# A change to a kernel

A Trainium2 kernel in raw Bass. Each change is traced through the code before it is run; then its result is given, and at the end why.

## The inputs

From the reference program:

~~~python
kernel_name = 'mk_flamingo_gated_d1_seqx_r2_16b317'
~~~

The reference program's inputs, by name, type and shape:

~~~text
x: float32 [16, 256, 1024]
ctx_1024: float32 [16, 256, 512]
mask_Bx1x2048_ff1: float32 [16, 1, 1024]
mask_Bx1x1024_ff1: float32 [16, 1, 512]
g_xattn: float32 [1]
g_ffn: float32 [1]
L0_xattn_wq: float32 [256, 256]
L0_xattn_bq: float32 [256]
L0_xattn_wk: float32 [256, 256]
L0_xattn_bk: float32 [256]
L0_xattn_wv: float32 [256, 256]
L0_xattn_bv: float32 [256]
L0_xattn_wo: float32 [256, 256]
L0_xattn_bo: float32 [256]
L0_xattn_gamma: float32 [256]
L0_xattn_beta: float32 [256]
L0_ffn_w1: float32 [1024, 1024]
L0_ffn_w3: float32 [1024, 1024]
L0_ffn_w2: float32 [1024, 1024]
L0_ffn_wr: float32 [8, 1024]
~~~

## The kernel

This version passes the check below. Parts that the changes do not touch are left out, as marked.

~~~python
from contextlib import ExitStack
import concourse.bass as bass
from concourse import mybir
ALU = mybir.AluOpType
ACT = mybir.ActivationFunctionType
AX = mybir.AxisListType
F32 = mybir.dt.float32
F16 = mybir.dt.float16
I32 = mybir.dt.int32
U32 = mybir.dt.uint32
RMAX = bass.bass_isa.ReduceOp.max
P = 128
NB = 16
S = 256
T = 1024
TC = 512
HD = 32
NE = 8
CH = S // P
TT = T // P
CT = TC // P
PAIRS = NB // 2
TOK = 2 * S
FT = T // P
KT = TOK // P
GROUPS = FT + 2 * KT
STAGES = 15
EPS = 1e-5
SCORE = 1.0 / float(S // 8 ** 0.5)
XS = 1024.0
MS = 8.0
SMALL = 16 * 15
W1_MAX = 1
W1_TR = range(3, 7)
W3_MAX = (0, 1)
W3_TR = range(2, 6)
ROUTER = 6
H1S = 2.0 ** -21
H2S = 2.0 ** -26
def build(nc, a, out):
    ctx = ExitStack()
    def sb(name, shape, dt=F32):
        return ctx.enter_context(nc.sbuf_tensor(name, shape, dt))
    def sem(name):
        return ctx.enter_context(nc.semaphore(name))
    def need(eng, s, count):
        if isinstance(count, int) and count <= 0:
            return
        eng.wait_ge(s, count)
    with ctx:
# ... lines 51 to 53 left out
        w1f, w3f = (w[:, :, :, :].rearrange("p k a t -> p (k a t)").bitcast(F32) for w in (w1b, w3b))
        w1n, w3n = (w.rearrange("p (k f c) -> p k f c", k=FT, f=FT) for w in (w1f, w3f))
# ... lines 56 to 100 left out
        mv2 = sb("mv2", [P, 2, 2])
        mvc = sb("mvc", [P, 8, 2])
        co = sb("co", [P, 4, 2])
        co2 = sb("co2", [P, 4, 2])
        coc = sb("coc", [P, 5, 8])
        dg = sb("dg", [P, CH, HD])
        dr = sb("dr", [P, 3, CH])
        gcol = sb("gcol", [P, 2, CH])
        tg = sb("tg", [P, 2])
        wmx = sb("wmx", [P, FT])
        sc = sb("sc", [P, 3, 4])
        fs = sb("fs", [P, 4])
        lg = sb("lg", [P, KT, 2 * NE])
        lgs = sb("lgs", [P, KT, NE])
        top = sb("top", [P, KT, 8])
        topi = sb("topi", [P, KT, 8], U32)
        topf = sb("topf", [P, KT, 2])
        spare = sb("spare", [P, 1])
        gd = sb("gd", [P, 4, KT])
# ... lines 120 to 124 left out
        wrs = x_hi[0:NE, 0].rearrange("p c t -> p (c t)").bitcast(F32)
        out8 = x_lo[0:NE, 0].rearrange("p c t -> p (c t)").bitcast(F32)
        bank = [ctx.enter_context(nc.psum_tensor(f"bank{n}", [P, 512], F32)) for n in range(8)]
        att = bank[0:4]
        fbk = bank[4:6]
        rbk, abk = bank[6], bank[7]
        wbk = bank[4:8]
        x_in = [sem(f"x_in{b}") for b in range(2)]
        out_done = [sem(f"out_done{b}") for b in range(2)]
        names = """y_in mrow_in w1_in w3_in small_in
            ident_set s_zero sc_zero w_part w_max w_all w_clamp w_bits w_scale w_tr w_hi w_lo wr_tr wr_hi wr_lo
            ws_stat ws_mv ws_var ws_rstd ws_coef ws_norm ws_tr ws_copy
            mask_tr mask_copy mask_sq tg_set gcol_set bias_set fs_part fs_set
            mcur_set ln1_stat ln1_mv ln1_var ln1_rstd ln1_coef xs_ready xhi_ready xlo_ready mtmp_step xpre_ready
            qk_mm qk_evac q_ready sc_mm sm_copy sm_max sm_sub sm_exp sm_sum sm_rec s_ready
            t1_mm t1_evac mt_mm mt_hi mt_lo cb_mm cb_evac
            ub_part ub_ready e_mm e_xt u_ready u_stat cn_mv cn_var cn_rstd cn_mask cn_coef v_ready
            f_mm x2_ready ln2_stat ln2_mv ln2_var ln2_rstd ln2_coef xs2_ready g_mm xt_hi_set xt_lo_set
            z_mm th_ready z_used h_hi h_lo acc_mm acc_ready
# ... lines 144 to 146 left out
        sm = {n: sem(n) for n in names}
# ... lines 148 to 159 left out
        def _(sp):
            def load_x(j):
                for b in range(2):
                    need(sp, out_done[b], 16 * j)
                    need(sp, sm["xs2_ready"], 2 * j + b - 1)
                    sp.dma_start(xa[b], xd[2 * j + b]).then_inc(x_in[b], 16)
            def load_y(q):
                need(sp, sm["qk_mm"], CT * q)
                sp.dma_start(ya[:, :, :], yd[q]).then_inc(sm["y_in"], 16)
            def load_mask(q):
                need(sp, sm["xpre_ready"], q)
                sp.dma_start(mrow[:, :], a["mask"][q, 0, :].partition_broadcast(P)).then_inc(sm["mrow_in"], 16)
            def store(j):
                for b in range(2):
                    q = 2 * j + b
                    need(sp, sm["x2_ready"], 4 * q + 4)
                    sp.dma_start(od[q], xa[b]).then_inc(out_done[b], 16)
            def pair(j, last=False):
                load_x(j)
                for q in (2 * j + 1,) if last else (2 * j + 1, 2 * j + 2):
                    load_y(q)
                    load_mask(q)
                store(j)
            load_x(0)
            for q in (0, 1, 2):
                load_y(q)
                load_mask(q)
            store(0)
            with sp.Fori(0, PAIRS - 2) as i:
                pair(i + 1)
            pair(PAIRS - 1, last=True)
            for b in range(2):
                sp.wait_ge(out_done[b], 16 * PAIRS)
            sp.wait_ge(sm["g_mm"], 4 * NB)
            sp.dma_start(w2st, a["w2"].rearrange("(f p) d -> p f d", p=P)).then_inc(sm["w2_in"], 16)
            sp.dma_start(wrs, out[0, 0:NE, :]).then_inc(sm["row_in"], 16)
            sp.wait_ge(sm["fin_ready"], 2)
            sp.dma_start(out[0, 0:NE, :], out8).then_inc(sm["fin_out"], 16)
            sp.wait_ge(sm["fin_out"], 16)
        @block.gpsimd
        def _(pool):
            pool.memset(ident[:, :], 0.0)
            pool.memset(nhalf[:, :], -0.5)
            pool.memset(minus[:, :], -1.0)
            pool.memset(sc[:, :, :], 0.0).then_inc(sm["sc_zero"], 1)
            pool.memset(sblk[:, :, :, :], 0.0)
            pool.memset(acc[:, :, :], 0.0).then_inc(sm["acc_ready"], 1)
            pool.memset(bv_b[:, :, :], 1.0)
            pool.iota(iot[:, :], pattern=[[1, NE]], base=0, channel_multiplier=0,
                      allow_small_or_imprecise_dtypes=True).then_inc(sm["s_zero"], 1)
            pool.wait_ge(sm["s_zero"], 1)
            pool.affine_select(out=ident[:, :], in_=ident[:, :], compare_op=ALU.not_equal, fill=1.0,
                               base=0, pattern=[[-1, P]], channel_multiplier=1).then_inc(sm["ident_set"], 1)
            def coefs(q, mvt, cot, n, eps, scale, what, used, mask=None):
# ... lines 214 to 229 left out
                pool.tensor_tensor(cot[:, 3, 0:n], cot[:, 1, 0:n], cot[:, 2, 0:n], ALU.mult).then_inc(s_coef, 1)
            def largest(n, k):
                pool.wait_ge(sm["w_max"], n + 1)
                pool.partition_all_reduce(sc[:, k, 1:2], sc[:, k, 0:1], P, RMAX).then_inc(sm["w_all"], 1)
            def ln1(q):
                coefs(q, mv, co, CH, EPS, XS, "ln1", (sm["xs_ready"], q))
            def attention(j, s):
                b, q = s % 2, 2 * j + s % 2
                if s in (0, 1):
                    ln1(q)
                if s in (2, 3):
                    pool.wait_ge(sm["xhi_ready"], q + 1)
                    pool.tensor_tensor(x_lo[:, b], xs[b], x_hi[:, b], ALU.subtract).then_inc(sm["xlo_ready"], 1)
                if s in (4, 5):
                    for n in range(4):
                        c, h = n // 2, slice(TC * (n % 2), TC * (n % 2) + TC)
                        if n == 0:
                            pool.wait_ge(sm["mrow_in"], 16 * (q + 1))
                            pool.wait_ge(sm["gcol_set"], 1)
                            need(pool, sm["xpre_ready"], q)
                        else:
                            pool.wait_ge(sm["mtmp_step"], 7 * q + 2 * n)
                        pool.tensor_tensor(mtmp[:, :], mrow[:, h], gcol[:, 1, c:c + 1].broadcast_to([P, TC]), ALU.mult)\
                            .then_inc(sm["mtmp_step"], 1)
                        pool.wait_ge(sm["mtmp_step"], 7 * q + 2 * n + 1)
                        pool.tensor_tensor(xa[b][:, c, h], xa[b][:, c, h], mtmp[:, :], ALU.add)\
                            .then_inc(sm["mtmp_step" if n < 3 else "xpre_ready"], 1)
                if s in (7, 8):
                    b, q = s - 7, 2 * j + s - 7
                    coefs(q, mvc, coc, TT, EPS * XS * XS, 1.0, "cn", (sm["v_ready"], TT * q), m1c[:, b, :])
                if s in (10, 11):
                    q = 2 * j + s - 10
                    coefs(q, mv2, co2, CH, EPS, XS, "ln2", (sm["xs2_ready"], q))
            ln1(0)
            ln1(1)
            coefs(0, mvc, coc, 8, EPS, 1.0, "ws", None)
            largest(0, 2)
            for s in range(2, STAGES):
                if s == 4:
                    largest(1, 0)
                attention(0, s)
            for s in range(STAGES):
                attention(1, s)
                if s == 0:
                    largest(2, 1)
            with pool.Fori(0, PAIRS - 2) as i:
                for s in range(STAGES):
                    attention(i + 2, s)
        @block.tensor
        def _(pe):
            def prepare():
                pe.wait_ge(sm["ident_set"], 1)
                pe.wait_ge(sm["small_in"], SMALL)
                pe.transpose(fbk[0][:, 0:P], msk, ident[:, :])
                pe.transpose(fbk[0][:, P:P + NB * CT], mskc, ident[0:NB * CT, 0:NB * CT])
                pe.transpose(fbk[0][:, 2 * P:2 * P + 6], vrow, ident[0:6, 0:6]).then_inc(sm["mask_tr"], 1)
                for d in range(FT):
                    last = pe.transpose(fbk[1][:, NE * d:NE * d + NE], wrs[:, P * d:P * d + P], ident[0:NE, 0:NE])
                last.then_inc(sm["wr_tr"], 1)
                pe.wait_ge(sm["ws_norm"], 8)
                for n in range(3):
                    for r in range(4):
                        w, o, c = (r // 2, r % 2, n) if n < 2 else (3, r % 2, r // 2)
                        last = pe.transpose(att[n][:, P * r:P * r + P], ws[:, 2 * w + o, P * c:P * c + P], ident[:, :])
                    last.then_inc(sm["ws_tr"], 1)
                pe.wait_ge(sm["ws_copy"], 3)
            def weight(i):
                src, n = (w1n, w3n)[i // 16], i % 16
                if i == 0:
                    pe.wait_ge(sm["mask_copy"], 1)
                    pe.wait_ge(sm["wr_lo"], 1)
                if n == 0:
                    pe.wait_ge(sm[("w1_in", "w3_in")[i // 16]], 16 * FT)
                need(pe, sm["w_lo"], i - 3 if i < 16 else i - 1)
                bk = wbk[i % 4] if i < 16 else wbk[2 + i % 2]
                for r in range(4):
                    last = pe.transpose(bk[:, P * r:P * r + P], src[:, n // 2, 4 * (n % 2) + r, :], ident[:, :])
                last.then_inc(sm["w_tr"], 1)
            def project(q, b, t):
                if t == 0:
                    pe.wait_ge(sm["y_in"], 16 * (q + 1))
                if b == 0:
                    need(pe, sm["xt_lo_set"], 4 * q - 3 + t)
                elif t == 2:
                    pe.wait_ge(sm["sm_copy"], q)
                for c in range(CH):
                    mm = pe.matmul(att[t][:, :], ya[:, c, P * t:P * t + P], wqk[:, c, :],
                                   start=c == 0, stop=c == CH - 1)
                mm.then_inc(sm["qk_mm"], 1)
            def scores(q, b):
                pe.wait_ge(sm["q_ready"], CT * (q + 1))
                for g in range(CH):
                    for t in range(CT):
                        mm = pe.matmul(att[2][:, P * g:P * g + P], qk[b][:, t, P * g:P * g + P],
                                       qk[b][:, t, S + P * g:S + P * g + P], start=t == 0, stop=t == CT - 1)
                mm.then_inc(sm["sc_mm"], 1)
            def out_times_scores(q, b):
                pe.wait_ge(sm["s_ready"], q + 1)
                if b == 1:
                    pe.wait_ge(sm["cb_evac"], q)
                for g in range(CH):
                    mm = pe.matmul(att[3][:, S * g:S * g + S], sblk[:, b, g, :], wo_t[:, g, :], start=True, stop=True)
                mm.then_inc(sm["t1_mm"], 1)
            def times_value(q, b):
                pe.wait_ge(sm["t1_evac"], q + 1)
                need(pe, *((sm["sm_copy"], q + 2) if b == 0 else (sm["mt_lo"], q)))
                for c in range(CH):
                    for g in range(CH):
                        mm = pe.matmul(att[2][:, S * c:S * c + S], wv_n[:, g, P * c:P * c + P], t1[:, g, :],
                                       start=g == 0, stop=g == CH - 1)
                mm.then_inc(sm["mt_mm"], 1)
                for g in range(CH):
                    mm = pe.matmul(att[3][:, 0:S], bv_b[:, g, :], t1[:, g, :], start=g == 0, stop=g == CH - 1)
                mm.then_inc(sm["cb_mm"], 1)
            def long_product(q, b, t):
                if t == 0:
                    pe.wait_ge(sm["xlo_ready"], q + 1)
                    pe.wait_ge(sm["mt_lo"], q + 1)
                if t >= 4 or b == 1:
                    need(pe, sm["u_ready"], TT * q + t - 3)
                elif t == 3:
                    pe.wait_ge(sm["cb_evac"], q + 2)
                bk = att[t % 4]
                for c in range(CH):
                    pe.transpose(bk[:, P * c:P * c + P], xs[b][:, c, P * t:P * t + P], ident[:, :])
                n = 0
                for c in range(CH):
                    for left, right in ((x_hi, m_hi), (x_hi, m_lo), (x_lo, m_hi)):
                        mm = pe.matmul(bk[:, S:2 * S], left[:, b, c, P * t:P * t + P], right[:, b, c, :],
                                       start=n == 0, stop=n == 5)
                        n += 1
                mm.then_inc(sm["e_mm"], 1)
            def attention_back(q, b, n):
                pe.wait_ge(sm["v_ready"], TT * q + 4 * (n % 2) + 4)
                if b == 1:
                    need(pe, sm["x2_ready"], 4 * q + n - 3)
                else:
                    need(pe, sm["u_ready"], TT * (q + 1) + 5 + n)
                for r in range(4):
                    mm = pe.transpose(att[n][:, P * r:P * r + P],
                                      u[b][:, 4 * (n % 2) + r, P * (n // 2):P * (n // 2) + P], ident[:, :])
                mm.then_inc(sm["f_mm"], 1)
            def tokens_transposed(q, b, n):
# ... lines 373 to 381 left out
                mm.then_inc(sm["g_mm"], 1)
            def attention(j, s, d):
                b = s % 2
                if s in (0, 2) and d % 2 == 0:
                    project(2 * j + s // 2, s // 2, d // 2)
                elif s in (1, 3) and d == 0:
                    scores(2 * j + s // 2, s // 2)
                elif s in (3, 4) and d == 4:
                    out_times_scores(2 * j + s - 3, s - 3)
                elif (s, d) in ((4, 0), (5, 2)):
                    times_value(2 * j + s - 4, s - 4)
                elif s in (7, 8):
                    b = s - 7
                    long_product(2 * j + b, b, d)
                elif s in (10, 11) and d % 2 == 0:
                    attention_back(2 * j + b, b, d // 2)
                elif s in (13, 14) and d % 2 == 0:
                    b = s - 13
                    tokens_transposed(2 * j + b, b, d // 2)
            def ffn(j, g, d):
                if g == GROUPS:
                    j, g = j + 1, 0
                bk = fbk[g % 2]
                if d == 0 and g == 0:
                    need(pe, sm["z_used"], GROUPS * j - 1)
                if d == 0 and g > 1:
                    need(pe, sm["z_used"], GROUPS * j + g - 1)
                if g < FT:
                    if g == 0 and d == 0:
                        pe.wait_ge(sm["xt_lo_set"], 8 * (j + 1))
                    f = slice(P * g, P * g + P)
                    parts = ((w1_hi[:, d, f], xt_hi[:, d, :]), (w1_hi[:, d, f], xt_lo[:, d, :]),
                             (w1_lo[:, d, f], xt_hi[:, d, :]))
                else:
                    if g == FT:
                        pe.wait_ge(sm["h_lo"], GROUPS * j + d + 1)
                    k, f = (g - FT) // 2, slice(TOK * (g % 2), TOK * (g % 2) + TOK)
                    tok = slice(P * k, P * k + P)
                    parts = ((h1_hi[:, d, tok], w3_hi[:, d, f]), (h1_hi[:, d, tok], w3_lo[:, d, f]),
                             (h1_lo[:, d, tok], w3_hi[:, d, f]))
                for n, (left, right) in enumerate(parts):
                    mm = pe.matmul(bk[:, :], left, right, start=d == 0 and n == 0, stop=d == FT - 1 and n == 2)
                if d == FT - 1:
                    mm.then_inc(sm["z_mm"], 1)
            def router(j):
                for k in range(KT):
                    for d in range(FT):
                        for n, x in enumerate((xt_hi, xt_lo)):
                            mm = pe.matmul(rbk[:, 16 * k:16 * k + 16], x[:, d, P * k:P * k + P], wr_t[:, d, :],
                                           start=d == 0 and n == 0, stop=d == FT - 1 and n == 1)
                mm.then_inc(sm["rt_mm"], 1)
# ... lines 433 to 445 left out
            def value_out(n):
                k, h = n // 2, n % 2
                if n == 0:
                    pe.wait_ge(sm["w2_in"], 16)
                need(pe, sm["w2_copy"], n - 3)
                for r in range(4):
                    mm = pe.transpose(att[n % 4][:, P * r:P * r + P], w2st[:, 4 * h + r, P * k:P * k + P], ident[:, :])
                mm.then_inc(sm["w2_tr"], 1)
            def group(j, g, ja=None, w3=False):
                for d in range(FT):
                    if w3 and g in W3_TR and d % 4 == 0:
                        for i in (0, 1):
                            weight(16 + 4 * (g - W3_TR[0]) + d // 2 + i)
                    if ja is not None:
                        attention(ja, g - 1, d)
                    ffn(j, g, d)
                if g == ROUTER:
                    if w3:
                        pe.wait_ge(sm["w_lo"], 32)
                    router(j)
                if FT < g <= GROUPS:
                    gated_sum(j, g - 1)
            def result(ks):
                for h in range(2):
                    for k in ks:
                        mm = pe.matmul(att[h][0:NE, :], acs[:, k, :], w2t[:, k, 512 * h:512 * h + 512],
                                       start=k == 0, stop=k == FT - 1)
                    if k == FT - 1:
                        mm.then_inc(sm["fin_mm"], 1)
            prepare()
            for s in range(STAGES):
                for d in range(FT):
                    attention(0, s, d)
                if s in W1_TR:
                    for i in range(4):
                        weight(4 * (s - W1_TR[0]) + i)
            pe.wait_ge(sm["w_lo"], 16)
            group(0, 0)
            for g in range(1, GROUPS + 1):
                group(0, g, 1, w3=True)
            with pe.Fori(0, PAIRS - 2) as i:
                for g in range(1, GROUPS + 1):
                    group(i + 1, g, i + 2)
            for g in range(1, GROUPS):
                group(PAIRS - 1, g)
                if g >= FT:
                    value_out(2 * (g - FT))
# ... lines 493 to 500 left out
        def _(act):
            def normed(q, b, c_, s_coef, s_done):
                act.wait_ge(s_coef, q + 1)
                for c in range(CH):
                    ins = act.activation(xs[b][:, c, :], xa[b][:, c, :], ACT.Identity,
                                         bias=c_[:, 3, c:c + 1], scale=c_[:, 2, c:c + 1])
                ins.then_inc(s_done, 1)
# ... lines 508 to 512 left out
                       (bo_b[:, :], a["bo"].partition_broadcast(P)),
                       (vrow[0:2, :], a["bv"].rearrange("(c p) -> c p", p=P)),
                       (vrow[2:4, :], a["gamma"].rearrange("(c p) -> c p", p=P)),
                       (vrow[4:6, :], a["beta"].rearrange("(c p) -> c p", p=P)),
                       (graw[:, 0:1], a["g_xattn"].partition_broadcast(P)),
                       (graw[:, 1:2], a["g_ffn"].partition_broadcast(P))]
            assert SMALL == 16 * len(smalls)
            for dst, src in smalls:
                act.dma_start(dst, src).then_inc(sm["small_in"], 16)
            for w, dst in (("w1", w1n), ("w3", w3n)):
                for k in range(FT):
                    act.dma_start(dst[:, k], a[w].rearrange("(f p) (k c) -> k p f c", p=P, c=P)[k])\
                        .then_inc(sm[w + "_in"], 16)
            for b in range(2):
                normed(b, b, co, sm["ln1_coef"], sm["xs_ready"])
            act.wait_ge(sm["small_in"], SMALL)
            act.activation(tg[:, :], graw, ACT.Tanh).then_inc(sm["tg_set"], 1)
            act.wait_ge(sm["ws_coef"], 1)
            for n in range(8):
                dst = wv_n[:, n - 4, :] if n in (4, 5) else ws[:, n, :]
                act.activation(dst, wn[:, n, :], ACT.Identity, bias=coc[:, 3, n:n + 1], scale=coc[:, 2, n:n + 1])\
                    .then_inc(sm["ws_norm"], 1)
            for n in range(3):
                act.wait_ge(sm["ws_tr"], n + 1)
                dst = wqk[:, n, :] if n < 2 else wo_t[:, :, :]
                src = att[n][:, :] if n < 2 else att[n][:, :].rearrange("p (c n) -> p c n", c=CH)
                act.activation(dst, src, ACT.Copy).then_inc(sm["ws_copy"], 1)
            act.wait_ge(sm["w_scale"], 1)
            act.wait_ge(sm["wr_tr"], 1)
            act.activation(wr_t[:, :, 0:NE], fbk[1][:, 0:FT * NE].rearrange("p (d n) -> p d n", d=FT), ACT.Copy,
                           scale=sc[:, 2, 2:3]).then_inc(sm["wr_hi"], 1)
            def weight(i):
                dst, n, k = (w1_hi, w3_hi)[i // 16], i % 16, i // 16
                if n == 0:
                    act.wait_ge(sm["w_scale"], 2 + k)
                act.wait_ge(sm["w_tr"], 2 * (i // 2) + 2)
                bk = wbk[i % 4] if i < 16 else wbk[2 + i % 2]
                act.activation(dst[:, n // 2, 512 * (n % 2):512 * (n % 2) + 512], bk[:, :], ACT.Copy,
                               scale=sc[:, k, 2:3]).then_inc(sm["w_hi"], 1)
            def attention(j, s):
                b, q = s % 2, 2 * j + s % 2
                if s in (0, 1) and not (isinstance(j, int) and j == 0):
                    normed(q, b, co, sm["ln1_coef"], sm["xs_ready"])
                if s in (0, 2):
                    b, q = s // 2, 2 * j + s // 2
                    for t in range(CT):
                        act.wait_ge(sm["qk_evac"], CT * q + t + 1)
                        act.activation(qk[b][:, t, 0:S], qk[b][:, t, 0:S], ACT.Copy, scale=mcc[:, b, t:t + 1])\
                            .then_inc(sm["q_ready"], 1)
                if s in (1, 3):
                    q = 2 * j + s // 2
                    act.wait_ge(sm["sm_sub"], q + 1)
                    act.activation(dg[:, :, :], dg[:, :, :], ACT.Exp, scale=SCORE).then_inc(sm["sm_exp"], 1)
                if s in (4, 5):
                    b, q = s - 4, 2 * j + s - 4
                    act.wait_ge(sm["mt_mm"], q + 1)
                    act.activation(m_hi[:, b], att[2][:, :].rearrange("p (c n) -> p c n", c=CH), ACT.Copy, scale=MS)\
                        .then_inc(sm["mt_hi"], 1)
                    act.wait_ge(sm["cb_mm"], q + 1)
                    act.activation(cb[:, b, :], att[3][:, 0:S], ACT.Copy, scale=XS).then_inc(sm["cb_evac"], 1)
                if s in (3, 4):
                    q = 2 * j + s - 3
                    act.wait_ge(sm["t1_mm"], q + 1)
                    act.activation(t1[:, :, :], att[3][:, :].rearrange("p (c n) -> p c n", c=CH), ACT.Copy)\
                        .then_inc(sm["t1_evac"], 1)
                if s in (4, 5):
                    for t in range(TT):
                        ins = act.activation(u[b][:, t, :], bo_b[:, :], ACT.Copy, scale=m1c[:, b, t:t + 1])
                    ins.then_inc(sm["ub_part"], 1)
                if s in (8, 9):
                    b, q = s - 8, 2 * j + s - 8
                    act.wait_ge(sm["cn_coef"], q + 1)
                    for t in range(TT):
                        act.activation(u[b][:, t, :], u[b][:, t, :], ACT.Identity, bias=coc[:, 3, t:t + 1],
                                       scale=coc[:, 2, t:t + 1]).then_inc(sm["v_ready"], 1)
                if s in (11, 12):
                    normed(2 * j + s - 11, s - 11, co2, sm["ln2_coef"], sm["xs2_ready"])
                if s in (13, 14):
                    b, q = s - 13, 2 * j + s - 13
                    for n in range(4):
                        act.wait_ge(sm["g_mm"], 4 * q + n + 1)
                        act.activation(xt_hi[:, 2 * n:2 * n + 2, S * b:S * b + S],
                                       att[n][:, :].rearrange("p (t n) -> p t n", t=2), ACT.Copy)\
                            .then_inc(sm["xt_hi_set"], 1)
            def ffn(j, g):
                first = g % GROUPS < FT
                act.wait_ge(sm["z_mm"], GROUPS * j + g + 1)
                act.activation(act_t[:, g % 2, :], fbk[g % 2][:, :], ACT.Tanh,
                               scale=fs[:, 0:1] if first else fs[:, 1:2]).then_inc(sm["th_ready"], 1)
                if FT + 2 <= g < GROUPS:
                    act.wait_ge(sm["acc_mm"], 8 * j + g - FT - 1)
                act.wait_ge(sm["z_used"], GROUPS * j + g + 1)
                act.activation(h1_hi[:, g % GROUPS, :] if first else h2_hi[:, g % 2, :], act_t[:, g % 2, :], ACT.Copy,
                               scale=H1S if first else H2S).then_inc(sm["h_hi"], 1)
            def gates(j):
                act.wait_ge(sm["rt_gap"], j + 1)
                act.activation(gd[:, 1, :], gd[:, 0, :], ACT.Exp, scale=fs[:, 2:3]).then_inc(sm["rt_exp"], 1)
            def group(j, g, ja=None, w3=False):
                split = w3 and g in W3_TR
                if split:
                    for i in (0, 1):
                        weight(16 + 4 * (g - W3_TR[0]) + i)
                if ja is not None:
                    attention(ja, g - 1)
                if split:
                    for i in (2, 3):
                        weight(16 + 4 * (g - W3_TR[0]) + i)
                if w3 and g == FT:
                    act.wait_ge(sm["fs_set"], 2)
                ffn(j, g)
                if g == ROUTER + 1:
                    gates(j)
            for s in range(STAGES):
                attention(0, s)
                if s in W1_TR:
                    for i in range(4):
                        weight(4 * (s - W1_TR[0]) + i)
            act.wait_ge(sm["fs_set"], 1)
            group(0, 0)
            for g in range(1, GROUPS + 1):
                group(0, g, 1, w3=True)
            with act.Fori(0, PAIRS - 2) as i:
                for g in range(1, GROUPS + 1):
                    group(i + 1, g, i + 2)
            for g in range(1, GROUPS):
                group(PAIRS - 1, g)
                if g >= FT:
                    for n in (2 * (g - FT), 2 * (g - FT) + 1):
                        act.wait_ge(sm["w2_tr"], n + 1)
                        at = slice(512 * (n % 2), 512 * (n % 2) + 512)
                        act.activation(w2t[:, n // 2, at], att[n % 4][:, :], ACT.Copy).then_inc(sm["w2_copy"], 1)
        @block.vector
        def _(dve):
            def carry():
                dve.memset(spare[:, :], 0.0)
            def scale_of(n, k, src, parts, axes=AX.X):
                dve.tensor_reduce(sc[0:parts, k, 0:1], src, axes, ALU.max,
                                  apply_absolute_value=True).then_inc(sm["w_max"], 1)
                dve.wait_ge(sm["w_all"], n + 1)
                dve.tensor_scalar(sc[:, k, 0:1], sc[:, k, 1:2], 1e-30, None, ALU.max).then_inc(sm["w_clamp"], 1)
                dve.wait_ge(sm["w_clamp"], n + 1)
                si = sc[:, k, :].bitcast(I32)
                dve.tensor_scalar(si[:, 0:1], si[:, 0:1], 0x7F800000, None, ALU.bitwise_and)\
                    .then_inc(sm["w_bits"], 1)
                dve.wait_ge(sm["w_bits"], n + 1)
                dve.tensor_scalar(si[:, 2:3], si[:, 0:1], -1.0, float(268 << 23), ALU.mult, ALU.add)
                dve.tensor_scalar(si[:, 3:4], si[:, 0:1], -float(14 << 23), None, ALU.add)\
                    .then_inc(sm["w_scale"], 1)
                dve.wait_ge(sm["w_scale"], n + 1)
            def prepare():
                dve.wait_ge(sm["small_in"], SMALL)
                for n in range(8):
                    ins = dve.bn_stats(bst2[:, n, :], wn[:, n, :])
                ins.then_inc(sm["ws_stat"], 1)
                dve.wait_ge(sm["ws_stat"], 1)
                for n in range(8):
                    ins = dve.bn_aggr(mvc[:, n, :], bst2[:, n, :])
                ins.then_inc(sm["ws_mv"], 1)
                dve.wait_ge(sm["mask_tr"], 1)
                dve.tensor_copy(vcol, fbk[0][:, 2 * P:2 * P + 6])
                dve.tensor_copy(mtab[:, :, 0:16], fbk[0][:, 0:P].rearrange("p (j n) -> p j n", j=PAIRS))
                dve.tensor_copy(mtab[:, :, 48:56], fbk[0][:, P:P + 64].rearrange("p (j n) -> p j n", j=PAIRS))\
                    .then_inc(sm["mask_copy"], 1)
                dve.wait_ge(sm["mask_copy"], 1)
                dve.tensor_tensor(mtab[:, :, 16:32], mtab[:, :, 0:16], mtab[:, :, 0:16], ALU.mult)
                dve.tensor_tensor(mtab[:, :, 48:56], mtab[:, :, 48:56], mtab[:, :, 48:56], ALU.mult)\
                    .then_inc(sm["mask_sq"], 1)
                dve.wait_ge(sm["mask_sq"], 1)
                dve.tensor_scalar(mtab[:, :, 32:48], mtab[:, :, 16:32], 1.0 / MS, None, ALU.mult)\
                    .then_inc(sm["mask_sq"], 1)
                dve.wait_ge(sm["mask_sq"], 2)
                dve.wait_ge(sm["tg_set"], 1)
                dve.tensor_scalar(gcol[:, :, :], vcol[:, 2:6].rearrange("p (a c) -> p a c", a=2), tg[:, 0:1], None, ALU.mult).then_inc(sm["gcol_set"], 1)
                dve.tensor_scalar(bo_b[:, :], bo_b[:, :], XS, None, ALU.mult)
                dve.wait_ge(sm["s_zero"], 1)
                for g in range(CH):
                    ins = dve.tensor_scalar(bv_b[:, g, :], bv_b[:, g, :], vcol[:, g:g + 1], None, ALU.mult)
                ins.then_inc(sm["bias_set"], 1)
                dve.wait_ge(sm["bias_set"], 1)
                dve.wait_ge(sm["sc_zero"], 1)
                scale_of(0, 2, wrs, NE)
                dve.wait_ge(sm["wr_hi"], 1)
                dve.scalar_tensor_tensor(out=wr_t[:, :, NE:2 * NE],
                                         in0=fbk[1][:, 0:FT * NE].rearrange("p (d n) -> p d n", d=FT), scalar=sc[:, 2, 2:3], in1=wr_t[:, :, 0:NE], op0=ALU.mult, op1=ALU.subtract)\
                    .then_inc(sm["wr_lo"], 1)
            def w3_part(i):
                half = slice(4 * i, 4 * i + 4)
                if i == 0:
                    dve.wait_ge(sm["w3_in"], 16 * FT)
                dve.tensor_reduce(wmx[:, half], w3n[:, half], AX.XY, ALU.max, apply_absolute_value=True)\
                    .then_inc(sm["w_part"], 1)
                if i == 1:
                    dve.wait_ge(sm["w_part"], 2)
                    scale_of(2, 1, wmx[:, :], P)
            def weight(i):
                (hi, lo), n, k = ((w1_hi, w1_lo), (w3_hi, w3_lo))[i // 16], i % 16, i // 16
                at = slice(512 * (n % 2), 512 * (n % 2) + 512)
                bk = wbk[i % 4] if i < 16 else wbk[2 + i % 2]
                dve.wait_ge(sm["w_hi"], i + 1)
                dve.scalar_tensor_tensor(out=lo[:, n // 2, at], in0=bk[:, :], scalar=sc[:, k, 2:3],
                                         in1=hi[:, n // 2, at], op0=ALU.mult, op1=ALU.subtract)\
                    .then_inc(sm["w_lo"], 1)
            def scales(k):
                if k == 0:
                    dve.tensor_scalar(fs[:, 0:1], sc[:, 0, 3:4], 2.0 ** -11, None, ALU.mult)
                    dve.tensor_scalar(fs[:, 2:3], sc[:, 2, 3:4], 1.0 / XS, None, ALU.mult).then_inc(sm["fs_set"], 1)
                else:
                    dve.tensor_scalar(fs[:, 1:2], sc[:, 0, 3:4], sc[:, 1, 3:4], 2.0 ** 9, ALU.mult, ALU.mult)\
                        .then_inc(sm["fs_part"], 1)
                    dve.wait_ge(sm["fs_part"], 1)
                    dve.tensor_scalar(fs[:, 3:4], fs[:, 1:2], tg[:, 1:2], 2.0 ** 26, ALU.mult, ALU.mult)\
                        .then_inc(sm["fs_set"], 1)
# ... lines 725 to 737 left out
            def x_high(q, b):
                dve.wait_ge(sm["xs_ready"], q + 1)
                dve.tensor_copy(x_hi[:, b], xs[b]).then_inc(sm["xhi_ready"], 1)
            def softmax(q, b):
# ... lines 742 to 746 left out
                dve.wait_ge(sm["sm_copy"], q + 1)
                dve.tensor_reduce(dr[:, 0, :], dg[:, :, :], AX.X, ALU.max).then_inc(sm["sm_max"], 1)
                dve.wait_ge(sm["sm_max"], q + 1)
                dve.tensor_tensor(dg[:, :, :], dg[:, :, :], dr[:, 0, :].unsqueeze(2).broadcast_to([P, CH, HD]),
                                  ALU.subtract).then_inc(sm["sm_sub"], 1)
                dve.wait_ge(sm["sm_exp"], q + 1)
                dve.tensor_reduce(dr[:, 1, :], dg[:, :, :], AX.X, ALU.add).then_inc(sm["sm_sum"], 1)
                dve.wait_ge(sm["sm_sum"], q + 1)
                dve.reciprocal(dr[:, 2, :], dr[:, 1, :]).then_inc(sm["sm_rec"], 1)
# ... lines 756 to 761 left out
            def bias_tiles(q, b):
                dve.wait_ge(sm["ub_part"], q + 1)
                dve.wait_ge(sm["cb_evac"], q + 1)
                for t in range(TT):
                    ins = dve.scalar_tensor_tensor(out=u[b][:, t, :], in0=cb[:, b, :], scalar=m2c[:, b, t:t + 1],
                                                   in1=u[b][:, t, :], op0=ALU.mult, op1=ALU.add)
                ins.then_inc(sm["ub_ready"], 1)
            def attention_out(q, b):
                dve.wait_ge(sm["ub_ready"], q + 1)
                def stats(t):
                    dve.wait_ge(sm["u_ready"], TT * q + t + 1)
                    dve.bn_stats(bst2[:, t, :], u[b][:, t, :]).then_inc(sm["u_stat"], 1)
# ... lines 774 to 789 left out
            def residual(q, b):
                dve.wait_ge(sm["xpre_ready"], q + 1)
                dve.wait_ge(*((sm["ln1_mv"], q + 2) if b == 0 else (sm["ln2_mv"], q)))
                def stats(n):
                    dve.wait_ge(sm["x2_ready"], 4 * q + n + 1)
                    dve.bn_stats(bst[:, n, :], xa[b][:, n // 2, TC * (n % 2):TC * (n % 2) + TC])\
                        .then_inc(sm["ln2_stat"], 1)
# ... lines 797 to 809 left out
                ins.then_inc(sm["ln2_mv"], 1)
            def attention(j, s):
                if s == 0:
                    need(dve, sm["cn_coef"], 2 * j)
                    need(dve, sm["q_ready"], 2 * CT * j)
                    dve.tensor_copy(mcur[:, :], mtab[:, j, :]).then_inc(sm["mcur_set"], 1)
                    dve.wait_ge(sm["mcur_set"], j + 1)
                first = isinstance(j, int) and j == 0
                if s in (0, 1) and not first:
                    ln1(j, s)
                if s in (0, 2):
                    b, q = s // 2, 2 * j + s // 2
                    for t in range(CT):
                        dve.wait_ge(sm["qk_mm"], CT * q + t + 1)
                        dve.tensor_tensor(qk[b][:, t, :], att[t][:, :], qkb_b[:, :], ALU.add)\
                            .then_inc(sm["qk_evac"], 1)
                if s in (1, 3):
                    softmax(2 * j + s // 2, s // 2)
                if s in (1, 2) and not first:
                    x_high(2 * j + s - 1, s - 1)
                if s in (5, 6):
                    bias_tiles(2 * j + s - 5, s - 5)
                if s in (4, 5):
                    b, q = s - 4, 2 * j + s - 4
                    dve.wait_ge(sm["mt_hi"], q + 1)
                    dve.scalar_tensor_tensor(out=m_lo[:, b], in0=att[2][:, :].rearrange("p (c n) -> p c n", c=CH), scalar=MS,
                                             in1=m_hi[:, b], op0=ALU.mult, op1=ALU.subtract).then_inc(sm["mt_lo"], 1)
                if s in (7, 8):
                    attention_out(2 * j + s - 7, s - 7)
                if s in (10, 11):
                    residual(2 * j + s - 10, s - 10)
                if s in (13, 14):
                    b, q = s - 13, 2 * j + s - 13
                    for n in range(4):
                        dve.wait_ge(sm["xt_hi_set"], 4 * q + n + 1)
                        dve.tensor_tensor(xt_lo[:, 2 * n:2 * n + 2, S * b:S * b + S],
                                          att[n][:, :].rearrange("p (t n) -> p t n", t=2),
                                          xt_hi[:, 2 * n:2 * n + 2, S * b:S * b + S], ALU.subtract)\
                            .then_inc(sm["xt_lo_set"], 1)
            def ffn(j, g):
                buf, first = act_t[:, g % 2, :], g % GROUPS < FT
                dve.wait_ge(sm["th_ready"], GROUPS * j + g + 1)
                dve.scalar_tensor_tensor(out=buf, in0=buf, scalar=1.0, in1=fbk[g % 2][:, :], op0=ALU.add, op1=ALU.mult)\
                    .then_inc(sm["z_used"], 1)
                dve.wait_ge(sm["h_hi"], GROUPS * j + g + 1)
                hi = h1_hi[:, g % GROUPS, :] if first else h2_hi[:, g % 2, :]
                lo = h1_lo[:, g % GROUPS, :] if first else h2_lo[:, g % 2, :]
                dve.scalar_tensor_tensor(out=lo, in0=buf, scalar=H1S if first else H2S, in1=hi,
                                         op0=ALU.mult, op1=ALU.subtract).then_inc(sm["h_lo"], 1)
            def top_two(j):
                dve.wait_ge(sm["rt_mm"], j + 1)
                dve.tensor_copy(lg[:, :, :], rbk[:, 0:KT * 16].rearrange("p (k n) -> p k n", k=KT))\
                    .then_inc(sm["rt_copy"], 1)
                dve.wait_ge(sm["rt_copy"], j + 1)
                dve.tensor_tensor(lgs[:, :, :], lg[:, :, 0:NE], lg[:, :, NE:2 * NE], ALU.add).then_inc(sm["rt_sum"], 1)
                dve.wait_ge(sm["rt_sum"], j + 1)
                carry()
                for k in range(KT):
                    ins = dve.max(top[:, k, :], lgs[:, k, :])
                ins.then_inc(sm["rt_max"], 1)
                dve.wait_ge(sm["rt_max"], j + 1)
                dve.tensor_tensor(gd[:, 0, :], top[:, :, 1], top[:, :, 0], ALU.subtract).then_inc(sm["rt_gap"], 1)
                for k in range(KT):
                    ins = dve.max_index(topi[:, k, :], top[:, k, :], lgs[:, k, :])
                ins.then_inc(sm["rt_idx"], 1)
                dve.wait_ge(sm["rt_idx"], j + 1)
                dve.tensor_copy(topf[:, :, :], topi[:, :, 0:2]).then_inc(sm["rt_idx2"], 1)
            def gates(j):
                dve.wait_ge(sm["rt_exp"], j + 1)
                dve.tensor_scalar(gd[:, 0, :], gd[:, 1, :], 1.0, None, ALU.add).then_inc(sm["rt_den"], 1)
                dve.wait_ge(sm["rt_den"], j + 1)
                dve.reciprocal(gd[:, 2, :], gd[:, 0, :]).then_inc(sm["rt_g1"], 1)
                dve.wait_ge(sm["rt_idx2"], j + 1)
                for n, e in enumerate((e1t, e2t)):
                    ins = dve.tensor_tensor(e[:, :, :], iot[:, :].unsqueeze(1).broadcast_to([P, KT, NE]),
                                            topf[:, :, n].unsqueeze(2).broadcast_to([P, KT, NE]), ALU.is_equal)
                ins.then_inc(sm["rt_eq"], 1)
                dve.wait_ge(sm["rt_g1"], j + 1)
                dve.tensor_tensor(gd[:, 3, :], gd[:, 1, :], gd[:, 2, :], ALU.mult).then_inc(sm["rt_g2"], 1)
                dve.wait_ge(sm["rt_eq"], j + 1)
                dve.wait_ge(sm["rt_g2"], j + 1)
                for n, e in enumerate((e1t, e2t)):
                    ins = dve.tensor_tensor(e[:, :, :], e[:, :, :], gd[:, 2 + n, :].unsqueeze(2).broadcast_to([P, KT, NE]),
                                            ALU.mult)
                ins.then_inc(sm["rt_sel"], 1)
                dve.wait_ge(sm["rt_sel"], j + 1)
                dve.tensor_tensor(e1t[:, :, :], e1t[:, :, :], e2t[:, :, :], ALU.add).then_inc(sm["rt_gate"], 1)
                dve.wait_ge(sm["rt_gate"], j + 1)
                dve.tensor_copy(gts[:, :, 0:NE], e1t[:, :, :]).then_inc(sm["gates_hi"], 1)
                dve.wait_ge(sm["gates_hi"], j + 1)
                dve.tensor_tensor(gts[:, :, NE:2 * NE], e1t[:, :, :], gts[:, :, 0:NE], ALU.subtract)\
                    .then_inc(sm["gates_ready"], 1)
            def group(j, g, ja=None, w3=False):
                split = w3 and g in W3_TR
                if g == ROUTER + 2:
                    gates(j)
                if split:
                    for i in (0, 1):
                        weight(16 + 4 * (g - W3_TR[0]) + i)
                if ja is not None:
                    attention(ja, g - 1)
                if split:
                    for i in (2, 3):
                        weight(16 + 4 * (g - W3_TR[0]) + i)
                ffn(j, g)
                if w3 and g in W3_MAX:
                    w3_part(W3_MAX.index(g))
                    if g == W3_MAX[1]:
                        scales(1)
                if g == ROUTER + 1:
                    top_two(j)
            def add_sums(j):
                dve.wait_ge(sm["acc_mm"], 8 * (j + 1))
                dve.wait_ge(sm["acc_ready"], j + 1)
                dve.tensor_tensor(acc[:, :, :], acc[:, :, :], abk[:, 0:P].rearrange("p (k n) -> p k n", k=FT),
                                  ALU.add).then_inc(sm["acc_ready"], 1)
            def last_sums(h):
                blocks = slice(4 * h, 4 * h + 4)
                dve.wait_ge(sm["acc_mm"], 8 * PAIRS - 1 + h)
                dve.wait_ge(sm["acc_ready"], PAIRS + h)
                dve.tensor_tensor(acc[:, blocks, :], acc[:, blocks, :],
                                  abk[:, 64 * h:64 * h + 64].rearrange("p (k n) -> p k n", k=4), ALU.add)\
                    .then_inc(sm["acc_ready"], 1)
                dve.wait_ge(sm["acc_ready"], PAIRS + 1 + h)
                dve.tensor_tensor(acs[:, blocks, :], acc[:, blocks, 0:NE], acc[:, blocks, NE:2 * NE], ALU.add)\
                    .then_inc(sm["acs_set"], 1)
            ln1(0, 0)
            ln1(0, 1)
            prepare()
            x_high(0, 0)
            x_high(1, 1)
            for s in range(STAGES):
                attention(0, s)
                if s == W1_MAX:
                    dve.wait_ge(sm["w1_in"], 16 * FT)
                    scale_of(1, 0, w1f, P)
                    scales(0)
                if s in W1_TR:
                    for i in range(4):
                        weight(4 * (s - W1_TR[0]) + i)
            group(0, 0, w3=True)
            for g in range(1, GROUPS + 1):
                group(0, g, 1, w3=True)
            add_sums(0)
            with dve.Fori(0, PAIRS - 2) as i:
                for g in range(1, GROUPS + 1):
                    group(i + 1, g, i + 2)
                add_sums(i + 1)
            for g in range(1, GROUPS - 1):
                group(PAIRS - 1, g)
            last_sums(0)
            ffn(PAIRS - 1, GROUPS - 1)
            last_sums(1)
            dve.wait_ge(sm["row_in"], 16)
# ... lines 964 to 969 left out
_INS = {"x": "x", "ctx": "ctx_1024", "mask": "mask_Bx1x2048_ff1", "mask_cond": "mask_Bx1x1024_ff1",
# ... lines 971 to 975 left out
def kernel(**inputs):
# ... lines 977 to 982 left out
    for short, name in _INS.items():
        v = _np.ascontiguousarray(inputs[name])
        arrays[f"in_{short}_dram"] = v
        aps[short] = nc.dram_tensor(f"in_{short}_dram", v.shape, _mybir.dt.from_np(v.dtype), kind="ExternalInput").ap()
    out = nc.dram_tensor("out_0_dram", (NB, S, T), _mybir.dt.from_np(_np.dtype("float32")), kind="ExternalOutput").ap()
# ... lines 988 to 991 left out
~~~

## The check

Each version is built for the chip and then run in the instruction-level simulator with its race detector on. The run must end, and the outputs must be finite and agree with the reference within bounds. A version can fail by a data race, a semaphore race, a deadlock, NaN or inf, wrong values, a read of memory that it has not written, or a refusal by the build. The simulator fills memory that was never written with NaN and refuses most reads of bytes that still belong to an earlier tile. The race detector takes semaphore waits and drains, with what follows from them, as order. Queue order serves between TensorE's matmuls and transposes, except in the row-tile case below; on another engine it does not order a compute instruction's write after an earlier compute instruction's read, whatever the distance. It also counts as data races, when nothing orders them, two engines on one PSUM bank and 32-partition quadrant, reads included; two matmuls from different row tiles of one tiling mode into one bank and quadrant; and two Pool instructions in which different Q7 cores both read or both write the same 16 partitions, the cores being counted from each operand's start partition. A wait on an engine's compute instruction covers its earlier compute instructions. Most reads of SBUF or PSUM bytes last written under another tensor's name are refused, padding included.

## Change 1, to the kernel above

~~~diff
--- before.py
+++ after.py
@@ -30,11 +30,9 @@
 XS = 1024.0
 MS = 8.0
 SMALL = 16 * 15
-W1_MAX = 1
 W1_TR = range(3, 7)
-W3_MAX = (0, 1)
-W3_TR = range(2, 6)
-ROUTER = 6
+W3_TR = range(4, 8)
+ROUTER = 7
 H1S = 2.0 ** -21
 H2S = 2.0 ** -26
 def build(nc, a, out):
@@ -107,7 +105,7 @@
         dr = sb("dr", [P, 3, CH])
         gcol = sb("gcol", [P, 2, CH])
         tg = sb("tg", [P, 2])
-        wmx = sb("wmx", [P, FT])
+        wmx = sb("wmx", [P, 2, FT])
         sc = sb("sc", [P, 3, 4])
         fs = sb("fs", [P, 4])
         lg = sb("lg", [P, KT, 2 * NE])
@@ -131,7 +129,7 @@
         wbk = bank[4:8]
         x_in = [sem(f"x_in{b}") for b in range(2)]
         out_done = [sem(f"out_done{b}") for b in range(2)]
-        names = """y_in mrow_in w1_in w3_in small_in
+        names = """y_in mrow_in w1a_in w1b_in w3a_in w3b_in small_in
             ident_set s_zero sc_zero w_part w_max w_all w_clamp w_bits w_scale w_tr w_hi w_lo wr_tr wr_hi wr_lo
             ws_stat ws_mv ws_var ws_rstd ws_coef ws_norm ws_tr ws_copy
             mask_tr mask_copy mask_sq tg_set gcol_set bias_set fs_part fs_set
@@ -181,7 +179,13 @@
                     load_mask(q)
                 store(j)
             load_x(0)
-            for q in (0, 1, 2):
+            load_y(0)
+            load_mask(0)
+            for w, dst in (("w1", w1n), ("w3", w3n)):
+                for k in range(FT):
+                    sp.dma_start(dst[:, k], a[w].rearrange("(f p) (k c) -> k p f c", p=P, c=P)[k])\
+                        .then_inc(sm[w + "ab"[k // 4] + "_in"], 16)
+            for q in (1, 2):
                 load_y(q)
                 load_mask(q)
             store(0)
@@ -268,13 +272,10 @@
                 if s == 4:
                     largest(1, 0)
                 attention(0, s)
-            for s in range(STAGES):
-                attention(1, s)
-                if s == 0:
-                    largest(2, 1)
-            with pool.Fori(0, PAIRS - 2) as i:
+            largest(2, 1)
+            with pool.Fori(0, PAIRS - 1) as i:
                 for s in range(STAGES):
-                    attention(i + 2, s)
+                    attention(i + 1, s)
         @block.tensor
         def _(pe):
             def prepare():
@@ -299,7 +300,8 @@
                     pe.wait_ge(sm["mask_copy"], 1)
                     pe.wait_ge(sm["wr_lo"], 1)
                 if n == 0:
-                    pe.wait_ge(sm[("w1_in", "w3_in")[i // 16]], 16 * FT)
+                    for half in "ab":
+                        pe.wait_ge(sm[f"w{1 + 2 * (i // 16)}{half}_in"], 64)
                 need(pe, sm["w_lo"], i - 3 if i < 16 else i - 1)
                 bk = wbk[i % 4] if i < 16 else wbk[2 + i % 2]
                 for r in range(4):
@@ -347,8 +349,8 @@
                     pe.wait_ge(sm["mt_lo"], q + 1)
                 if t >= 4 or b == 1:
                     need(pe, sm["u_ready"], TT * q + t - 3)
-                elif t == 3:
-                    pe.wait_ge(sm["cb_evac"], q + 2)
+                elif t >= 2:
+                    pe.wait_ge(sm[("mt_lo", "cb_evac")[t - 2]], q + 2)
                 bk = att[t % 4]
                 for c in range(CH):
                     pe.transpose(bk[:, P * c:P * c + P], xs[b][:, c, P * t:P * t + P], ident[:, :])
@@ -474,11 +476,11 @@
                         mm.then_inc(sm["fin_mm"], 1)
             prepare()
             for s in range(STAGES):
-                for d in range(FT):
-                    attention(0, s, d)
                 if s in W1_TR:
                     for i in range(4):
                         weight(4 * (s - W1_TR[0]) + i)
+                for d in range(FT):
+                    attention(0, s, d)
             pe.wait_ge(sm["w_lo"], 16)
             group(0, 0)
             for g in range(1, GROUPS + 1):
@@ -519,10 +521,6 @@
             assert SMALL == 16 * len(smalls)
             for dst, src in smalls:
                 act.dma_start(dst, src).then_inc(sm["small_in"], 16)
-            for w, dst in (("w1", w1n), ("w3", w3n)):
-                for k in range(FT):
-                    act.dma_start(dst[:, k], a[w].rearrange("(f p) (k c) -> k p f c", p=P, c=P)[k])\
-                        .then_inc(sm[w + "_in"], 16)
             for b in range(2):
                 normed(b, b, co, sm["ln1_coef"], sm["xs_ready"])
             act.wait_ge(sm["small_in"], SMALL)
@@ -620,13 +618,13 @@
                 if w3 and g == FT:
                     act.wait_ge(sm["fs_set"], 2)
                 ffn(j, g)
-                if g == ROUTER + 1:
+                if g == ROUTER:
                     gates(j)
             for s in range(STAGES):
-                attention(0, s)
                 if s in W1_TR:
                     for i in range(4):
                         weight(4 * (s - W1_TR[0]) + i)
+                attention(0, s)
             act.wait_ge(sm["fs_set"], 1)
             group(0, 0)
             for g in range(1, GROUPS + 1):
@@ -645,8 +643,8 @@
         def _(dve):
             def carry():
                 dve.memset(spare[:, :], 0.0)
-            def scale_of(n, k, src, parts, axes=AX.X):
-                dve.tensor_reduce(sc[0:parts, k, 0:1], src, axes, ALU.max,
+            def scale_of(n, k, src, parts):
+                dve.tensor_reduce(sc[0:parts, k, 0:1], src, AX.X, ALU.max,
                                   apply_absolute_value=True).then_inc(sm["w_max"], 1)
                 dve.wait_ge(sm["w_all"], n + 1)
                 dve.tensor_scalar(sc[:, k, 0:1], sc[:, k, 1:2], 1e-30, None, ALU.max).then_inc(sm["w_clamp"], 1)
@@ -691,19 +689,20 @@
                 dve.wait_ge(sm["bias_set"], 1)
                 dve.wait_ge(sm["sc_zero"], 1)
                 scale_of(0, 2, wrs, NE)
+                largest_part(0, 0)
                 dve.wait_ge(sm["wr_hi"], 1)
                 dve.scalar_tensor_tensor(out=wr_t[:, :, NE:2 * NE],
                                          in0=fbk[1][:, 0:FT * NE].rearrange("p (d n) -> p d n", d=FT), scalar=sc[:, 2, 2:3], in1=wr_t[:, :, 0:NE], op0=ALU.mult, op1=ALU.subtract)\
                     .then_inc(sm["wr_lo"], 1)
-            def w3_part(i):
+            def largest_part(k, i):
                 half = slice(4 * i, 4 * i + 4)
-                if i == 0:
-                    dve.wait_ge(sm["w3_in"], 16 * FT)
-                dve.tensor_reduce(wmx[:, half], w3n[:, half], AX.XY, ALU.max, apply_absolute_value=True)\
+                dve.wait_ge(sm[f"w{1 + 2 * k}{'ab'[i]}_in"], 64)
+                dve.tensor_reduce(wmx[:, k, half], (w1n, w3n)[k][:, half], AX.XY, ALU.max, apply_absolute_value=True)\
                     .then_inc(sm["w_part"], 1)
                 if i == 1:
-                    dve.wait_ge(sm["w_part"], 2)
-                    scale_of(2, 1, wmx[:, :], P)
+                    dve.wait_ge(sm["w_part"], 2 * k + 2)
+                    scale_of(1 + k, k, wmx[:, k, :], P)
+                    scales(k)
             def weight(i):
                 (hi, lo), n, k = ((w1_hi, w1_lo), (w3_hi, w3_lo))[i // 16], i % 16, i // 16
                 at = slice(512 * (n % 2), 512 * (n % 2) + 512)
@@ -901,7 +900,7 @@
                     .then_inc(sm["gates_ready"], 1)
             def group(j, g, ja=None, w3=False):
                 split = w3 and g in W3_TR
-                if g == ROUTER + 2:
+                if g == ROUTER + 1:
                     gates(j)
                 if split:
                     for i in (0, 1):
@@ -912,11 +911,7 @@
                     for i in (2, 3):
                         weight(16 + 4 * (g - W3_TR[0]) + i)
                 ffn(j, g)
-                if w3 and g in W3_MAX:
-                    w3_part(W3_MAX.index(g))
-                    if g == W3_MAX[1]:
-                        scales(1)
-                if g == ROUTER + 1:
+                if g == ROUTER:
                     top_two(j)
             def add_sums(j):
                 dve.wait_ge(sm["acc_mm"], 8 * (j + 1))
@@ -939,15 +934,15 @@
             x_high(0, 0)
             x_high(1, 1)
             for s in range(STAGES):
-                attention(0, s)
-                if s == W1_MAX:
-                    dve.wait_ge(sm["w1_in"], 16 * FT)
-                    scale_of(1, 0, w1f, P)
-                    scales(0)
                 if s in W1_TR:
                     for i in range(4):
                         weight(4 * (s - W1_TR[0]) + i)
-            group(0, 0, w3=True)
+                attention(0, s)
+                if s == 0:
+                    largest_part(0, 1)
+                if s in (12, 14):
+                    largest_part(1, (s - 12) // 2)
+            group(0, 0)
             for g in range(1, GROUPS + 1):
                 group(0, g, 1, w3=True)
             add_sums(0)
~~~

### Trace

**Step 1. The hunks in order.**
- Constants: `W1_MAX` and `W3_MAX` go, `W3_TR` becomes groups 4..7, and `ROUTER` becomes 7.
- `wmx` becomes [P, 2, FT], 32 bytes per partition more.
- `w1_in` and `w3_in` become `w1a_in w1b_in w3a_in w3b_in`.
- SP: the 16 weight DMAs move here from ACT, after the first y and mask.
- Pool: `largest(2, 1)` now follows pair 0, and one Fori covers pairs 1..7.
- PE `weight`: waits for both halves at 64.
- PE `long_product`: for b == 0, t == 2 waits `mt_lo` at q + 2.
- PE, ACT and DVE: the w1 pieces of a stage precede its attention.
- ACT and DVE: `gates` and `top_two` conditions are restated with the new `ROUTER`.
- DVE: `largest_part(k, i)` replaces `w3_part` and the whole-w1 reduction. It runs in `prepare`, after s = 0, and after s = 12 and 14.

**Step 2. Can SP stall before the weight DMAs?** `load_x(0)` has counts 0, -1 and 0, `load_y(0)` has `CT * 0`, and `load_mask(0)` has 0, and `need` skips all of these. The DMAs issue at once. k = 0..3 gives 4 × 16 = 64 on `w1a_in`, and k = 4..7 gives 64 on `w1b_in`; w3 is alike. DMA completions may mix, as the Trainium skill's DMA page warns, but every wait is for the full sum of a half's four transfers, so no partial count can pass. The printed code keeps no other user of the old names.

**Step 3. Shapes and first writers of `wmx`.** `w1n[:, 0:4]` is [P, 4, 8, 128], and `AX.XY` leaves [P, 4] in `wmx[:, k, half]`. `scale_of(1 + k, k, wmx[:, k, :], P)` reduces [P, 8] along X. Before it comes `wait_ge(w_part, 2 * k + 2)`: 2 for w1, 4 for w3. Both halves are written and waited for; no column goes unwritten.

**Step 4. The maxima and Pool: is there a cycle?** In `prepare`, `scale_of(0, ...)` needs `w_all` 1, from `largest(0, 2)`, and `largest_part(0, 0)` then needs only DMA. After s = 0, DVE raises `w_max` to 2 and waits for `w_all` 2. Pool issues `largest(1, 0)` before s = 4; ahead of it are s = 2 and 3, whose waits are `xhi_ready` 1 and 2, met by `x_high(0, 0)` and `x_high(1, 1)` before the stage loop. No cycle there.
After s = 14, DVE waits for `w_all` 3. Pool reaches `largest(2, 1)` after its pair 0 stages, the last being `ln2` at s = 11, which rests on DVE stage 11 or earlier and on ACT `normed` at 11 and 12. The bodies of `coefs` and `residual` are left out; the printed order of calls shows no later DVE work feeding them. Pool's loop then gives pairs 1..7 for i = 0..6, the same list as before.

**Step 5. Scales.** `scales(0)` follows `scale_of(1, 0)`, which ends by waiting for `w_scale` 2, so `sc[:, 0, 3:4]` and `sc[:, 2, 3:4]` are set. `scales(1)` reads `tg`, waited for in `prepare`. `fs_set` goes to 1, then 2, matching ACT's waits.

**Step 6. w1 pieces before attention: do the engines still meet?** PE at s = 3 issues pieces 0..3 into banks 4..7 after `mask_copy` and `wr_lo`. At s = 4, piece 7 needs `w_lo` 4, from DVE's start of s = 3. At s = 6, piece 15 needs `w_lo` 12, from DVE's start of s = 5. ACT waits `2 * (i // 2) + 2` transposes, issued together. DVE s = 4 needs `mt_hi` from ACT s = 4, which needs PE s = 4, already issued before PE's s = 5 pieces. No wait points forward.

**Step 7. What did the old position cover on bank 2?** Formerly piece 15 waited for `w_lo` 12, which lay behind DVE's `mt_lo` of q = 1 at s = 5. Now piece 11 comes before that read, so `long_product(0, 0, 2)` could overwrite `att[2]` under it. The new line `pe.wait_ge(sm[("mt_lo", "cb_evac")[t - 2]], q + 2)` waits for `mt_lo` 2 at t = 2 and `cb_evac` 2 at t = 3. A middle pair, q = 6, waits for 8. Both come from stage 5 work, with no dependence on stage 7. Indices stay 0 and 1, since t >= 4 takes the earlier branch.

**Step 8. Other PE writes in pair 0.** Project(1) on banks 0..1 follows scores(0), which waited `q_ready` 4, behind every `qk_evac` of q = 0; its t = 2 waits `sm_copy` 1. scores(1) waits `q_ready` 8. times_value(0) waits `sm_copy` 2; out_times_scores(1) waits `cb_evac` 1; times_value(1) waits `mt_lo` 1. attention_back(0) waits `u_ready` 13 + n. None relied on the moved pieces. `tokens_transposed` is left out and not touched.

**Step 9. The removed reduction after s = 1.** Its self-waits also ordered softmax(0) before softmax(1). Could softmax(1) now rewrite `dg` while softmax(0) still reads it? Its first lines are left out, but `scores(1)` depends on `q_ready` 8, ACT's `q_ready` follows `qk_evac` 8, and those DVE adds come after all of softmax(0) in its queue; a wait on them covers it. The dependency of sc_mm on scores(1) carries the order to DVE, provided the softmax waits for its scores, as its PSUM source demands. `dr` is rewritten only after `sm_copy` 2 or later waits.

**Step 10. w3 in groups 4..7.** Banks 6 and 7 alternate; piece i waits `w_lo` i - 1. At g = 4, d = 4, piece 18 needs 17, given at DVE's group start; at g = 5, piece 20 needs 19, from piece 18 after DVE stage 3, whose PE inputs are already issued. At g = 7, stage 6, piece 31 needs 30, from piece 29 at the start of that group on DVE. ACT stages 3..6 need no PE stage beyond their own. The maxima of w3 precede `w_scale` 3, for which ACT waits before its first write, so any sharing of bytes between stage and halves stays ordered.

**Step 11. The router at 7.** PE finishes ffn(0, 7), waits `w_lo` 32, then writes bank 6; bank 6's last reader was piece 30. DVE's `top_two` at g == 7 and `gates` at 8, and ACT's `gates` at 7, stay at the same groups as before. DVE reaches `rt_mm` after its ffn(j, 7), which PE's router does not need. The first `w3_hi` read is g = 8, and `gated_sum` on bank 7 starts at g = 9. For the next pair, `z_used` lies behind the earlier `rt_copy`, so bank 6 is free. `xt_hi` is rewritten only after later `g_mm`, behind the router in PE order.

**Step 12. Weighing.** No fault was found. The riskiest access is the bank 2 write at t = 2 of `long_product`, closed by the new `mt_lo` wait. Residual doubt sits in the left-out lines of softmax, attention_out and coefs. The forecast is a pass.

Verdict before the run: it passes the check (chance of passing: 84 in 100).

### Result

The version passed the check.

## Why change 1 passed

A near version failed with a data race:

~~~text
PsumBankConflict: PSUM bank conflict (core 0): PE WRITE(bank2) and the earlier Activation READ(bank2) both use PSUM bank 2, partitions 0-31, and nothing orders them: the earlier instruction is Activation instruction #67 and engine PE is only synchronized with Activation instructions through #66.
Prior Instruction I-3488 : ACT Activation wait:S[mt_mm]>=2 out=[dt.float16@m_hi_set+512:[[1024, 128], [1, 512]]] in=[dt.float32@bank2_set:[[512, 128], [1, 512]], 0, 8, 0] func=ActivationFunctionType.Copy  update:S[mt_hi]++1
[cut]
~~~

From that version to this one:

~~~diff
--- before.py
+++ after.py
@@ -350,6 +350,6 @@
                 if t >= 4 or b == 1:
                     need(pe, sm["u_ready"], TT * q + t - 3)
-                elif t == 3:
-                    pe.wait_ge(sm["cb_evac"], q + 2)
+                elif t >= 2:
+                    pe.wait_ge(sm[("mt_lo", "cb_evac")[t - 2]], q + 2)
                 bk = att[t % 4]
                 for c in range(CH):
~~~

The place where the near version broke is PSUM bank 2 in pair 0. `times_value(1, 1)` writes `att[2]`; ACT reads it into `m_hi` and DVE reads it again for `m_lo`, ending in `mt_lo` 2. `long_product(0, 0, 2)` then writes `att[2]`. At t == 0 its wait on `mt_lo` is only for q + 1, which is 1.

Before the change, w1 pieces followed the attention of their stage, and DVE's pieces 8 to 11 came after its `mt_lo` of q = 1. PE's piece 15 waits `w_lo` 12, so it carried that order. With pieces first, `w_lo` 12 precedes that read.

The near version keeps `elif t == 3` with `cb_evac`, so t = 2 has no wait for the q = 1 readers. Its message names exactly this: PE writing bank 2 after the ACT instruction that waits `mt_mm` >= 2 and increments `mt_hi`. The passing line `pe.wait_ge(sm[("mt_lo", "cb_evac")[t - 2]], q + 2)` waits for `mt_lo` 2; DVE reached that only after waiting `mt_hi` 2, so both readers are covered. The rule, that engines sharing a bank and quadrant must be ordered, is in the message and in the Trainium skill's PSUM page.

On a chip. No chip run of this version is shown, and a pass in the simulator leaves that open.

The trace in hindsight. The forecast was right, and step 7 decided it: it found the lost cover on bank 2 and the new `mt_lo` wait. It spoke of DVE's read; the message names ACT's, which the same wait covers through `mt_hi`.

Step 7's counts stand: piece 15 still waits for `w_lo` 12, and piece 11 does now precede the read. Step 4 is false in "and on ACT `normed` at 11 and 12": the `normed` call at s = 12 itself waits for `ln2_coef` 2, which Pool raises at its s = 11, so Pool cannot rest on that call; the step's conclusion that there is no cycle holds.

Steps 4, 8 and 9 rested partly on left-out bodies of `coefs`, `residual`, `tokens_transposed` and softmax; the pass settles those doubts for the checker.

To carry over. When pieces of work are moved ahead of a stage, check for each PSUM bank which later write took its order from a semaphore those pieces raised, and whether a direct wait on the bank's last reader replaces it.
